# A change to a kernel

A Trainium2 kernel in Tile for eight cores. Each change is traced through the code before it is run; then its result is given, and at the end why.

## The inputs

From the reference program:

~~~python
kernel_name = 'mk_adj_resnorm_d2_adj_r2_97401a'
~~~

The reference program's inputs, by name, type and shape, before any split over the cores:

~~~text
x: bfloat16 [8, 1024, 384]
adj: bfloat16 [8, 1024, 1024]
L0_gnn_Wq: bfloat16 [384, 384]
L0_gnn_Wk: bfloat16 [384, 384]
L0_gnn_Wv: bfloat16 [384, 384]
L0_gnn_bv: bfloat16 [384]
L0_gnn_Wo: bfloat16 [384, 384]
L0_gnn_bo: bfloat16 [384]
L1_gnn_Wq: bfloat16 [384, 384]
L1_gnn_Wk: bfloat16 [384, 384]
L1_gnn_Wv: bfloat16 [384, 384]
L1_gnn_bv: bfloat16 [384]
L1_gnn_Wo: bfloat16 [384, 384]
L1_gnn_bo: bfloat16 [384]
~~~

## The kernel

This version passes the check below.

~~~python
import concourse.bass as bass
from concourse import mybir
from concourse.masks import make_identity
AF = mybir.ActivationFunctionType
OP = mybir.AluOpType
BF = mybir.dt.bfloat16
F32 = mybir.dt.float32
NTOK, D, H = 1024, 384, 12
SCALE = D ** -0.5
EPS = 1e-5
PE_BIAS = (0,)
POOL_MUL = (7,)
RANKS = ("core_a", "core_b", "hbm")
def input_shard_spec():
    return {"x": (RANKS, None, None), "adj": (RANKS, None, None)}
def kernel(tc, ins, outs):
    nc = tc.nc
    out = outs[0]
    from contextlib import ExitStack
    with ExitStack() as es:
        cp = es.enter_context(tc.tile_pool(name="const", bufs=1))
        pp = es.enter_context(tc.tile_pool(name="pring", bufs=10))
        ep = es.enter_context(tc.tile_pool(name="every", bufs=2))
        wp = es.enter_context(tc.tile_pool(name="work", bufs=2))
        ps_s = es.enter_context(tc.tile_pool(name="ps_s", bufs=3, space=bass.MemoryType.PSUM))
        ps_o = es.enter_context(tc.tile_pool(name="ps_o", bufs=1, space=bass.MemoryType.PSUM))
        xT0 = cp.tile([128, 3, NTOK], BF, name="xT0")
        xT1 = xT0
        xn0 = cp.tile([128, 8, D], BF, name="xn0")
        xn1 = cp.tile([128, 8, D], BF, name="xn1")
        adjT = cp.tile([128, 8, NTOK], BF, name="adjT")
        W = {}
        x = ins["x"]
        adj = ins["adj"]
        for l in range(2):
            for n in ("Wq", "Wk", "Wv", "Wo"):
                W[n, l] = cp.tile([128, 3, D], BF, name=f"{n}{l}")
        def loadw(n, l, lo=0, hi=D):
            nc.sync.dma_start_transpose(out=W[n, l][:, :, lo:hi], in_=ins[f"L{l}_gnn_{n}"][lo:hi, :])
        def loadx(c):
            nc.sync.dma_start_transpose(out=xT0[:, :, c * 512:(c + 1) * 512], in_=x[0, c * 512:(c + 1) * 512, :])
        def loada(c, k0, k1):
            nc.sync.dma_start_transpose(out=adjT[:, k0:k1, c * 512:(c + 1) * 512],
                                        in_=adj[0, c * 512:(c + 1) * 512, k0 * 128:k1 * 128])
        loadw("Wq", 0, 0, 128)
        loadw("Wk", 0, 0, 128)
        loadx(0)
        loada(0, 0, 4)
        loadw("Wv", 0)
        loadx(1)
        loada(0, 4, 8)
        loadw("Wq", 0, 128, 384)
        loadw("Wk", 0, 128, 384)
        loada(1, 0, 8)
        loadw("Wo", 0)
        for n in ("Wq", "Wk", "Wv", "Wo"):
            loadw(n, 1)
        nc.sync.dma_start(out=xn0[:], in_=x[0].rearrange("(a p) d -> p a d", p=128))
        bvt, cpad = {}, {}
        for l in range(2):
            bvt[l] = cp.tile([128, 3], BF, name=f"bv{l}")
            nc.scalar.dma_start(out=bvt[l][:], in_=ins[f"L{l}_gnn_bv"].rearrange("(a p) -> p a", p=128))
        bo = cp.tile([1, 2, D], BF, name="bo")
        for l in range(2):
            nc.scalar.dma_start(out=bo[:, l, :], in_=ins[f"L{l}_gnn_bo"].rearrange("(a p) -> a p", a=1))
        ident = cp.tile([128, 128], BF, name="ident")
        ident2 = cp.tile([128, 128], BF, name="ident2")
        make_identity(nc, ident[:])
        nc.gpsimd.tensor_scalar(ident2[:], ident[:], 2.0, 0.0, OP.mult, OP.add)
        idb = [ident2, ident]
        ones = cp.tile([128, 128], BF, name="ones")
        nc.gpsimd.memset(ones[:], 1.0)
        sel = cp.tile([128, 128], BF, name="sel")
        nc.gpsimd.memset(sel[:], 0.0)
        nc.gpsimd.memset(sel[0:1, :], 1.0)
        half = cp.tile([128, 4], F32, name="half")
        nc.gpsimd.memset(half[:], -0.5)
        for l in range(2):
            cpad[l] = cp.tile([128, D], BF, name=f"cpad{l}")
            nc.gpsimd.memset(cpad[l][:], 0.0)
        qT = cp.tile([128, 3, NTOK], BF, name="qT")
        kT = cp.tile([128, 2, 3, NTOK], BF, name="kT")
        V = cp.tile([128, 2, 8, D], BF, name="V")
        OT = cp.tile([128, 3, NTOK], BF, name="OT")
        EK = [kt for kt in range(8) if kt not in PE_BIAS]
        E = cp.tile([128, 2, len(EK), NTOK], BF, name="E")
        mine = xn0
        def stile():
            return ps_s.tile([128, 2, 512], F32, name="S")
        def exp_bias(kt, c):
            cs = slice(c * 512, (c + 1) * 512)
            e1 = wp.tile([128, 512], F32, name="e1")
            i = EK.index(kt)
            nc.scalar.activation(e1[:], adjT[:, kt, cs], AF.Exp)
            nc.gpsimd.tensor_tensor(E[:, 0, i, cs], e1[:], e1[:], OP.mult)
            nc.gpsimd.tensor_copy(E[:, 1, i, cs], e1[:])
        def rowbias(l):
            p = stile()[:, 0, :]
            for j in range(3):
                nc.tensor.matmul(p[0:1, 0:D], bvt[l][:, j:j + 1], W["Wo", l][:, j, :], start=(j == 0), stop=(j == 2))
            nc.vector.tensor_tensor(cpad[l][0:1, :], p[0:1, 0:D], bo[0:1, l, :], OP.add)
        def qk_proj(l, xT, g, c, act=False):
            p = stile()
            for i, wn in enumerate(("Wq", "Wk")):
                for j in range(3):
                    nc.tensor.matmul(p[:, i, :], W[wn, l][:, j, g * 128:(g + 1) * 128], xT[:, j, c * 512:(c + 1) * 512],
                                     start=(j == 0), stop=(j == 2))
            nc.vector.tensor_scalar_mul(qT[:, g, c * 512:(c + 1) * 512], p[:, 0, :], SCALE)
            if act:
                nc.scalar.copy(kT[:, l, g, c * 512:(c + 1) * 512], p[:, 1, :])
            else:
                nc.vector.tensor_copy(kT[:, l, g, c * 512:(c + 1) * 512], p[:, 1, :])
        def v_proj(l, xT, t):
            p = stile()
            for i in range(2):
                for j in range(3):
                    nc.tensor.matmul(p[:, i, 0:D], xT[:, j, (t + i) * 128:(t + i + 1) * 128], W["Wv", l][:, j, :],
                                     start=(j == 0), stop=(j == 2))
            nc.vector.tensor_copy(V[:, l, t:t + 2, :], p[:, :, 0:D])
        def scores(l, c, g, kt):
            P = pp.tile([128, 4, 512], BF, name="P")
            cs = slice(c * 512, (c + 1) * 512)
            pe = kt in PE_BIAS
            Ss = []
            for hp in range(2):
                S = stile()
                Ss.append(S)
                for i in range(2):
                    r = 32 * (2 * hp + i)
                    nc.tensor.matmul(S[:, i, :], kT[r:r + 32, l, g, kt * 128:(kt + 1) * 128],
                                     qT[r:r + 32, g, cs], start=True, stop=not pe)
            for hp in range(2):
                S = Ss[hp]
                if pe:
                    for i in range(2):
                        nc.tensor.matmul(S[:, i, :], idb[l][:], adjT[:, kt, cs], start=False, stop=True)
                Ph = P[:, 2 * hp:2 * hp + 2, :]
                nc.scalar.activation(Ph, S[:], AF.Exp)
                if not pe:
                    eng = nc.gpsimd if kt in POOL_MUL else nc.vector
                    eng.tensor_tensor(Ph, Ph, E[:, l, EK.index(kt), cs].unsqueeze(1).broadcast_to([128, 2, 512]), OP.mult)
            return P
        def av(l, g, kt, P, O, Z, first, last):
            for h in range(4):
                hh = 4 * g + h
                nc.tensor.matmul(O[32 * h:32 * h + 32, :], V[:, l, kt, hh * 32:hh * 32 + 32], P[:, h, :],
                                 start=first, stop=last, skip_group_check=True)
            for h in range(4):
                nc.tensor.matmul(Z[32 * h:32 * h + 32, :], ones[:, 0:32], P[:, h, :],
                                 start=first, stop=last, skip_group_check=True)
        def normalize(c, g, O, Z):
            T1 = wp.tile([128, 512], F32, name="T1")
            R = wp.tile([128, 16], F32, name="R")
            nc.vector.transpose(T1[:], Z[:])
            nc.vector.reciprocal(R[:], T1[:].rearrange("p (b k) -> p b k", k=32)[:, :, 0])
            T2 = wp.tile([128, 512], F32, name="T2")
            nc.vector.transpose(T2[:], R[:].unsqueeze(2).broadcast_to([128, 16, 32]))
            nc.vector.tensor_tensor(OT[:, g, c * 512:(c + 1) * 512], O[:], T2[:], OP.mult)
        LAG = 2
        def attention(l, c, order):
            done = {}
            seq = [(g, kt) for g in range(3) for kt in [k for gg, k in order if gg == g]]
            pos = 0
            cur = {}
            def drain(lag):
                nonlocal pos
                while pos < 24 and seq[pos] in done and len(done) - pos > lag:
                    g, kt = seq[pos]
                    if pos % 8 == 0:
                        cur["O"] = ps_o.tile([128, 512], F32, name="O")
                        cur["Z"] = ps_o.tile([128, 512], F32, name="Z")
                    av(l, g, kt, done[g, kt], cur["O"], cur["Z"], pos % 8 == 0, pos % 8 == 7)
                    if pos % 8 == 7:
                        normalize(c, g, cur["O"], cur["Z"])
                    pos += 1
            for g, kt in order:
                done[g, kt] = scores(l, c, g, kt)
                drain(LAG)
                yield
            drain(0)
        def finish(l, c, t, dst):
            tt = 4 * c + t
            y = stile()[:, 0, 0:D]
            for g in range(3):
                nc.tensor.matmul(y, OT[:, g, tt * 128:(tt + 1) * 128], W["Wo", l][:, g, :],
                                 start=(g == 0), stop=False)
            nc.tensor.matmul(y, ident[:], (xn0 if l == 0 else xn1)[:, tt, :], start=False, stop=False)
            nc.tensor.matmul(y, sel[:], cpad[l][:], start=False, stop=True)
            st = wp.tile([128, 6], F32, name="st")
            mv = wp.tile([128, 2], F32, name="mv")
            rs = wp.tile([128, 1], F32, name="rs")
            ve = wp.tile([128, 1], F32, name="ve")
            nc.vector.bn_stats(st[:], y)
            nc.vector.bn_aggr(mv[:], st[:])
            nc.vector.tensor_scalar_add(ve[:], mv[:, 1:2], EPS)
            nc.gpsimd.tensor_tensor(rs[:], ve[:], half[:, 0:1], OP.pow)
            nc.vector.tensor_scalar(dst, y, mv[:, 0:1], rs[:], OP.subtract, OP.mult)
        def to_xT(tt):
            p = stile()[:, 0, :].bitcast(BF)
            for j in range(3):
                nc.tensor.transpose(p[:, j * 128:(j + 1) * 128], xn1[:, tt, j * 128:(j + 1) * 128], ident[:])
            nc.vector.tensor_copy(xT1[:, :, tt * 128:(tt + 1) * 128], p[:, 0:D].rearrange("p (j k) -> p j k", j=3))
        ORD0 = [(g, kt) for g in range(3) for kt in range(8)]
        ORD1 = ([(0, kt) for kt in range(4)] + [(1, kt) for kt in range(4)] + [(0, kt) for kt in range(4, 8)]
                + [(1, kt) for kt in range(4, 8)] + [(2, kt) for kt in range(8)])
        qk_proj(0, xT0, 0, 0, act=True)
        at = attention(0, 0, ORD0)
        next(at)
        v_proj(0, xT0, 0)
        v_proj(0, xT0, 2)
        qk_proj(0, xT0, 0, 1)
        for kt in range(8):
            if kt in EK:
                exp_bias(kt, 0)
        v_proj(0, xT0, 4)
        v_proj(0, xT0, 6)
        for g in (1, 2):
            for c in range(2):
                qk_proj(0, xT0, g, c)
        for kt in range(8):
            if kt in EK:
                exp_bias(kt, 1)
        rowbias(0)
        rowbias(1)
        def run(at):
            for _ in at:
                pass
        def close0(c):
            for t in range(4):
                finish(0, c, t, xn1[:, 4 * c + t, :])
                to_xT(4 * c + t)
            for g in range(3):
                qk_proj(1, xT1, g, c)
            for t in (0, 2):
                v_proj(1, xT1, 4 * c + t)
        run(at)
        close0(0)
        run(attention(0, 1, ORD0))
        close0(1)
        every = []
        for c in range(2):
            run(attention(1, c, ORD1 if c == 0 else ORD0))
            for t in range(4):
                finish(1, c, t, mine[:, 4 * c + t, :])
            for h in range(2):
                ev = ep.tile([128, 8, 2 * D], BF, name="every")
                with tc.collective(replica_groups=[list(range(8))], shared_outs=[ev[:]], sems=1) as cc:
                    (recv,) = cc.sems
                    cc.remote_dma_broadcast_einops(ev[:], mine[:, 4 * c + 2 * h:4 * c + 2 * h + 2, :].rearrange("p t d -> p (t d)"),
                                                   remote_sem=recv, repeat="R p f -> S p R f")
                    cc.wait_inc(recv, 16, acquire=[ev[:]])
                r0 = c * 512 + h * 256
                for r in range(8):
                    eng = nc.sync if r % 2 == 0 else nc.scalar
                    eng.dma_start(out=out[r, r0:r0 + 256, :].rearrange("(t p) d -> p t d", p=128),
                                  in_=ev[:, r, :].rearrange("p (t d) -> p t d", t=2))
~~~

## The check

Each version is built for the chip and then run in the instruction-level simulator with its race detector on. The run must end, and the outputs must be finite and agree with the reference within bounds. A version can fail by a data race, a semaphore race, a deadlock, NaN or inf, wrong values, a read of memory that it has not written, or a refusal by the build. The simulator fills memory that was never written with NaN and refuses most reads of bytes that still belong to an earlier tile. Tile gives a tile its slot at its first write; tiles of one tag take their slots in the order in which the code first writes them, while other ready work may be reordered; a deadlock over slots is found when the kernel is built.

## Change 1, to the kernel above

~~~diff
--- before.py
+++ after.py
@@ -8,8 +8,8 @@
 NTOK, D, H = 1024, 384, 12
 SCALE = D ** -0.5
 EPS = 1e-5
-PE_BIAS = (0,)
-POOL_MUL = (7,)
+POOL_MUL = (6,)
+NP = 14
 RANKS = ("core_a", "core_b", "hbm")
 def input_shard_spec():
     return {"x": (RANKS, None, None), "adj": (RANKS, None, None)}
@@ -19,10 +19,11 @@
     from contextlib import ExitStack
     with ExitStack() as es:
         cp = es.enter_context(tc.tile_pool(name="const", bufs=1))
-        pp = es.enter_context(tc.tile_pool(name="pring", bufs=10))
-        ep = es.enter_context(tc.tile_pool(name="every", bufs=2))
+        pp = es.enter_context(tc.tile_pool(name="pring", bufs=NP))
+        ep = es.enter_context(tc.tile_pool(name="every", bufs=1))
         wp = es.enter_context(tc.tile_pool(name="work", bufs=2))
         ps_s = es.enter_context(tc.tile_pool(name="ps_s", bufs=3, space=bass.MemoryType.PSUM))
+        ps_m = es.enter_context(tc.tile_pool(name="ps_m", bufs=1, space=bass.MemoryType.PSUM))
         ps_o = es.enter_context(tc.tile_pool(name="ps_o", bufs=1, space=bass.MemoryType.PSUM))
         xT0 = cp.tile([128, 3, NTOK], BF, name="xT0")
         xT1 = xT0
@@ -82,48 +83,51 @@
         kT = cp.tile([128, 2, 3, NTOK], BF, name="kT")
         V = cp.tile([128, 2, 8, D], BF, name="V")
         OT = cp.tile([128, 3, NTOK], BF, name="OT")
-        EK = [kt for kt in range(8) if kt not in PE_BIAS]
-        E = cp.tile([128, 2, len(EK), NTOK], BF, name="E")
+        E1 = cp.tile([128, 8, NTOK], BF, name="E1")
+        E = [adjT, E1]
         mine = xn0
-        def stile():
-            return ps_s.tile([128, 2, 512], F32, name="S")
-        def exp_bias(kt, c):
+        def on_pe(l, c, g, kt):
+            return kt == 0 or (l == 0 and c == 0 and g == 0 and kt < 4)
+        def mtile():
+            return ps_m.tile([128, 512], F32, name="misc")
+        def exp_bias(kt, c, eng):
             cs = slice(c * 512, (c + 1) * 512)
             e1 = wp.tile([128, 512], F32, name="e1")
-            i = EK.index(kt)
             nc.scalar.activation(e1[:], adjT[:, kt, cs], AF.Exp)
-            nc.gpsimd.tensor_tensor(E[:, 0, i, cs], e1[:], e1[:], OP.mult)
-            nc.gpsimd.tensor_copy(E[:, 1, i, cs], e1[:])
+            eng.tensor_tensor(E[0][:, kt, cs], e1[:], e1[:], OP.mult)
+            nc.gpsimd.tensor_copy(E[1][:, kt, cs], e1[:])
         def rowbias(l):
-            p = stile()[:, 0, :]
+            p = mtile()
             for j in range(3):
                 nc.tensor.matmul(p[0:1, 0:D], bvt[l][:, j:j + 1], W["Wo", l][:, j, :], start=(j == 0), stop=(j == 2))
             nc.vector.tensor_tensor(cpad[l][0:1, :], p[0:1, 0:D], bo[0:1, l, :], OP.add)
-        def qk_proj(l, xT, g, c, act=False):
-            p = stile()
-            for i, wn in enumerate(("Wq", "Wk")):
-                for j in range(3):
-                    nc.tensor.matmul(p[:, i, :], W[wn, l][:, j, g * 128:(g + 1) * 128], xT[:, j, c * 512:(c + 1) * 512],
-                                     start=(j == 0), stop=(j == 2))
-            nc.vector.tensor_scalar_mul(qT[:, g, c * 512:(c + 1) * 512], p[:, 0, :], SCALE)
-            if act:
-                nc.scalar.copy(kT[:, l, g, c * 512:(c + 1) * 512], p[:, 1, :])
+        def proj(l, xT, wn, g, c, p, act=False):
+            for j in range(3):
+                nc.tensor.matmul(p, W[wn, l][:, j, g * 128:(g + 1) * 128], xT[:, j, c * 512:(c + 1) * 512],
+                                 start=(j == 0), stop=(j == 2))
+            if wn == "Wq":
+                nc.vector.tensor_scalar_mul(qT[:, g, c * 512:(c + 1) * 512], p, SCALE)
+            elif act:
+                nc.scalar.copy(kT[:, l, g, c * 512:(c + 1) * 512], p)
             else:
-                nc.vector.tensor_copy(kT[:, l, g, c * 512:(c + 1) * 512], p[:, 1, :])
+                nc.vector.tensor_copy(kT[:, l, g, c * 512:(c + 1) * 512], p)
+        def q_proj(l, xT, g, c):
+            proj(l, xT, "Wq", g, c, mtile()[:])
+        def k_proj(l, xT, g, c):
+            proj(l, xT, "Wk", g, c, mtile()[:])
         def v_proj(l, xT, t):
-            p = stile()
-            for i in range(2):
-                for j in range(3):
-                    nc.tensor.matmul(p[:, i, 0:D], xT[:, j, (t + i) * 128:(t + i + 1) * 128], W["Wv", l][:, j, :],
-                                     start=(j == 0), stop=(j == 2))
-            nc.vector.tensor_copy(V[:, l, t:t + 2, :], p[:, :, 0:D])
+            p = mtile()
+            for j in range(3):
+                nc.tensor.matmul(p[:, 0:D], xT[:, j, t * 128:(t + 1) * 128], W["Wv", l][:, j, :],
+                                 start=(j == 0), stop=(j == 2))
+            nc.vector.tensor_copy(V[:, l, t, :], p[:, 0:D])
         def scores(l, c, g, kt):
             P = pp.tile([128, 4, 512], BF, name="P")
             cs = slice(c * 512, (c + 1) * 512)
-            pe = kt in PE_BIAS
+            pe = on_pe(l, c, g, kt)
             Ss = []
             for hp in range(2):
-                S = stile()
+                S = ps_s.tile([128, 2, 512], F32, name="S")
                 Ss.append(S)
                 for i in range(2):
                     r = 32 * (2 * hp + i)
@@ -133,124 +137,182 @@
                 S = Ss[hp]
                 if pe:
                     for i in range(2):
-                        nc.tensor.matmul(S[:, i, :], idb[l][:], adjT[:, kt, cs], start=False, stop=True)
+                        nc.tensor.matmul(S[:, i, :], idb[l][:], adjT0[:, cs] if kt == 0 else adjT[:, kt, cs],
+                                         start=False, stop=True)
                 Ph = P[:, 2 * hp:2 * hp + 2, :]
                 nc.scalar.activation(Ph, S[:], AF.Exp)
                 if not pe:
                     eng = nc.gpsimd if kt in POOL_MUL else nc.vector
-                    eng.tensor_tensor(Ph, Ph, E[:, l, EK.index(kt), cs].unsqueeze(1).broadcast_to([128, 2, 512]), OP.mult)
+                    eng.tensor_tensor(Ph, Ph, E[l][:, kt, cs].unsqueeze(1).broadcast_to([128, 2, 512]), OP.mult)
             return P
-        def av(l, g, kt, P, O, Z, first, last):
+        def av(l, g, kt, P, OZ, half, first, last):
+            qs = slice(half * 256, (half + 1) * 256)
             for h in range(4):
                 hh = 4 * g + h
-                nc.tensor.matmul(O[32 * h:32 * h + 32, :], V[:, l, kt, hh * 32:hh * 32 + 32], P[:, h, :],
-                                 start=first, stop=last, skip_group_check=True)
+                nc.tensor.matmul(OZ[32 * h:32 * h + 32, 0:256], V[:, l, kt, hh * 32:hh * 32 + 32], P[:, h, qs],
+                                 start=first, stop=False, skip_group_check=True)
             for h in range(4):
-                nc.tensor.matmul(Z[32 * h:32 * h + 32, :], ones[:, 0:32], P[:, h, :],
-                                 start=first, stop=last, skip_group_check=True)
-        def normalize(c, g, O, Z):
-            T1 = wp.tile([128, 512], F32, name="T1")
-            R = wp.tile([128, 16], F32, name="R")
-            nc.vector.transpose(T1[:], Z[:])
+                nc.tensor.matmul(OZ[32 * h:32 * h + 32, 256:512], ones[:, 0:32], P[:, h, qs],
+                                 start=False, stop=last, skip_group_check=True)
+        def normalize(c, g, half, OZ):
+            T1 = wp.tile([128, 256], F32, name="T1")
+            R = wp.tile([128, 8], F32, name="R")
+            T2 = wp.tile([128, 256], F32, name="T2")
+            nc.vector.transpose(T1[:], OZ[:, 256:512])
             nc.vector.reciprocal(R[:], T1[:].rearrange("p (b k) -> p b k", k=32)[:, :, 0])
-            T2 = wp.tile([128, 512], F32, name="T2")
-            nc.vector.transpose(T2[:], R[:].unsqueeze(2).broadcast_to([128, 16, 32]))
-            nc.vector.tensor_tensor(OT[:, g, c * 512:(c + 1) * 512], O[:], T2[:], OP.mult)
-        LAG = 2
-        def attention(l, c, order):
-            done = {}
-            seq = [(g, kt) for g in range(3) for kt in [k for gg, k in order if gg == g]]
-            pos = 0
-            cur = {}
-            def drain(lag):
-                nonlocal pos
-                while pos < 24 and seq[pos] in done and len(done) - pos > lag:
-                    g, kt = seq[pos]
-                    if pos % 8 == 0:
-                        cur["O"] = ps_o.tile([128, 512], F32, name="O")
-                        cur["Z"] = ps_o.tile([128, 512], F32, name="Z")
-                    av(l, g, kt, done[g, kt], cur["O"], cur["Z"], pos % 8 == 0, pos % 8 == 7)
-                    if pos % 8 == 7:
-                        normalize(c, g, cur["O"], cur["Z"])
-                    pos += 1
-            for g, kt in order:
-                done[g, kt] = scores(l, c, g, kt)
-                drain(LAG)
-                yield
-            drain(0)
-        def finish(l, c, t, dst):
-            tt = 4 * c + t
-            y = stile()[:, 0, 0:D]
+            nc.vector.transpose(T2[:], R[:].unsqueeze(2).broadcast_to([128, 8, 32]))
+            q0 = c * 512 + half * 256
+            nc.vector.tensor_tensor(OT[:, g, q0:q0 + 256], OZ[:, 0:256], T2[:], OP.mult)
+        KT_AV = [kt for kt in range(8) if kt not in POOL_MUL] + list(POOL_MUL)
+        done = {}
+        avq = []
+        open_ = {}
+        closed = set()
+        bgq = []
+        state = dict(step=0)
+        held = {}
+        def add_av(l, c, stream):
             for g in range(3):
-                nc.tensor.matmul(y, OT[:, g, tt * 128:(tt + 1) * 128], W["Wo", l][:, g, :],
-                                 start=(g == 0), stop=False)
-            nc.tensor.matmul(y, ident[:], (xn0 if l == 0 else xn1)[:, tt, :], start=False, stop=False)
+                if g in stream:
+                    avq.extend((l, c, g, kt, (0, 1)) for kt in KT_AV)
+                else:
+                    avq.extend((l, c, g, kt, (h,)) for h in range(2) for kt in KT_AV)
+        def emit_av(cap, lag):
+            n = 0
+            while avq and n < cap:
+                l, c, g, kt, halves = avq[0]
+                if (l, c, g, kt) not in done or state["step"] - done[l, c, g, kt][1] < lag:
+                    break
+                first, last = kt == KT_AV[0], kt == KT_AV[-1]
+                if first and n and len(halves) == 1:
+                    break
+                avq.pop(0)
+                P = done[l, c, g, kt][0]
+                for h in halves:
+                    if first:
+                        open_[l, c, g, h] = (ps_m if len(halves) == 2 and h == 1 else ps_o).tile(
+                            [128, 512], F32, name="misc" if len(halves) == 2 and h == 1 else "OZ")
+                    if len(halves) == 2:
+                        held[l, c, g] = not last
+                    av(l, g, kt, P, open_[l, c, g, h], h, first, last)
+                    n += 1
+                    if last:
+                        normalize(c, g, h, open_.pop((l, c, g, h)))
+                        closed.add((l, c, g, h))
+                if last and len(halves) == 1:
+                    break
+        def emit_bg(k):
+            while bgq and k > 0 and bgq[0][0]() and not any(held.values()):
+                bgq.pop(0)[1]()
+                k -= 1
+        def steps(l, c, order, cap=3, lag=2, bg=1):
+            for n, (g, kt) in enumerate(order):
+                done[l, c, g, kt] = (scores(l, c, g, kt), state["step"])
+                state["step"] += 1
+                emit_av(cap, lag)
+                emit_bg(bg(n) if callable(bg) else bg)
+        def chunk_done(l, c):
+            return lambda: all((l, c, g, h) in closed for g in range(3) for h in range(2))
+        ysb = {}
+        def finish_mm(l, tt):
+            p = mtile()
+            y = p[:, 0:D]
+            ts_ = slice(tt * 128, (tt + 1) * 128)
+            for g in range(3):
+                nc.tensor.matmul(y, OT[:, g, ts_], W["Wo", l][:, g, :], start=(g == 0), stop=False)
             nc.tensor.matmul(y, sel[:], cpad[l][:], start=False, stop=True)
+            ys = wp.tile([128, D], F32, name="ys")
+            nc.vector.tensor_tensor(ys[:], y, (xn0 if l == 0 else xn1)[:, tt, :], OP.add)
+            return ys
+        def finish(l, tt, dst):
+            ys = finish_mm(l, tt)
             st = wp.tile([128, 6], F32, name="st")
             mv = wp.tile([128, 2], F32, name="mv")
             rs = wp.tile([128, 1], F32, name="rs")
             ve = wp.tile([128, 1], F32, name="ve")
-            nc.vector.bn_stats(st[:], y)
+            nc.vector.bn_stats(st[:], ys[:])
             nc.vector.bn_aggr(mv[:], st[:])
             nc.vector.tensor_scalar_add(ve[:], mv[:, 1:2], EPS)
             nc.gpsimd.tensor_tensor(rs[:], ve[:], half[:, 0:1], OP.pow)
-            nc.vector.tensor_scalar(dst, y, mv[:, 0:1], rs[:], OP.subtract, OP.mult)
+            nc.vector.tensor_scalar(dst[:, tt, :], ys[:], mv[:, 0:1], rs[:], OP.subtract, OP.mult)
         def to_xT(tt):
-            p = stile()[:, 0, :].bitcast(BF)
+            pb = mtile()[:].bitcast(BF)
             for j in range(3):
-                nc.tensor.transpose(p[:, j * 128:(j + 1) * 128], xn1[:, tt, j * 128:(j + 1) * 128], ident[:])
-            nc.vector.tensor_copy(xT1[:, :, tt * 128:(tt + 1) * 128], p[:, 0:D].rearrange("p (j k) -> p j k", j=3))
+                nc.tensor.transpose(pb[:, j * 128:(j + 1) * 128], xn1[:, tt, j * 128:(j + 1) * 128], ident[:])
+            nc.vector.tensor_copy(xT1[:, :, tt * 128:(tt + 1) * 128],
+                                  pb[:, 0:D].rearrange("p (j k) -> p j k", j=3))
+        def close0(c):
+            cond = chunk_done(0, c)
+            fs = [lambda t=t: finish(0, 4 * c + t, xn1) for t in range(4)]
+            fs += [lambda t=t: to_xT(4 * c + t) for t in range(4)]
+            fs += [lambda g=g: k_proj(1, xT1, g, c) for g in range(2)]
+            fs += [lambda t=t: v_proj(1, xT1, 4 * c + t) for t in range(4)]
+            fs += [lambda: k_proj(1, xT1, 2, c)]
+            fs += [lambda g=g: q_proj(1, xT1, g, c) for g in range(3)]
+            bgq.extend((cond, f) for f in fs)
+        coll = {}
+        def send(i):
+            ev = ep.tile([128, 8, 2 * D], BF, name="every")
+            stk = ExitStack()
+            cc = stk.enter_context(tc.collective(replica_groups=[list(range(8))], shared_outs=[ev[:]], sems=1))
+            (recv,) = cc.sems
+            cc.remote_dma_broadcast_einops(ev[:], mine[:, 2 * i:2 * i + 2, :].rearrange("p t d -> p (t d)"),
+                                           remote_sem=recv, repeat="R p f -> S p R f")
+            coll[i] = (ev, stk, cc, recv)
+        def store(i):
+            ev, stk, cc, recv = coll.pop(i)
+            cc.wait_inc(recv, 16, acquire=[ev[:]])
+            stk.close()
+            for r in range(8):
+                eng = nc.sync if (r % 2 == 0 or i < 2) else nc.scalar
+                eng.dma_start(out=out[r, i * 256:(i + 1) * 256, :].rearrange("(t p) d -> p t d", p=128),
+                              in_=ev[:, r, :].rearrange("p (t d) -> p t d", t=2))
         ORD0 = [(g, kt) for g in range(3) for kt in range(8)]
         ORD1 = ([(0, kt) for kt in range(4)] + [(1, kt) for kt in range(4)] + [(0, kt) for kt in range(4, 8)]
                 + [(1, kt) for kt in range(4, 8)] + [(2, kt) for kt in range(8)])
-        qk_proj(0, xT0, 0, 0, act=True)
-        at = attention(0, 0, ORD0)
-        next(at)
-        v_proj(0, xT0, 0)
-        v_proj(0, xT0, 2)
-        qk_proj(0, xT0, 0, 1)
-        for kt in range(8):
-            if kt in EK:
-                exp_bias(kt, 0)
-        v_proj(0, xT0, 4)
-        v_proj(0, xT0, 6)
-        for g in (1, 2):
+        always = lambda: True
+        adjT0 = adjT[:, 0, :]
+        for l in range(2):
             for c in range(2):
-                qk_proj(0, xT0, g, c)
-        for kt in range(8):
-            if kt in EK:
-                exp_bias(kt, 1)
-        rowbias(0)
-        rowbias(1)
-        def run(at):
-            for _ in at:
-                pass
-        def close0(c):
-            for t in range(4):
-                finish(0, c, t, xn1[:, 4 * c + t, :])
-                to_xT(4 * c + t)
-            for g in range(3):
-                qk_proj(1, xT1, g, c)
-            for t in (0, 2):
-                v_proj(1, xT1, 4 * c + t)
-        run(at)
-        close0(0)
-        run(attention(0, 1, ORD0))
-        close0(1)
-        every = []
-        for c in range(2):
-            run(attention(1, c, ORD1 if c == 0 else ORD0))
-            for t in range(4):
-                finish(1, c, t, mine[:, 4 * c + t, :])
-            for h in range(2):
-                ev = ep.tile([128, 8, 2 * D], BF, name="every")
-                with tc.collective(replica_groups=[list(range(8))], shared_outs=[ev[:]], sems=1) as cc:
-                    (recv,) = cc.sems
-                    cc.remote_dma_broadcast_einops(ev[:], mine[:, 4 * c + 2 * h:4 * c + 2 * h + 2, :].rearrange("p t d -> p (t d)"),
-                                                   remote_sem=recv, repeat="R p f -> S p R f")
-                    cc.wait_inc(recv, 16, acquire=[ev[:]])
-                r0 = c * 512 + h * 256
-                for r in range(8):
-                    eng = nc.sync if r % 2 == 0 else nc.scalar
-                    eng.dma_start(out=out[r, r0:r0 + 256, :].rearrange("(t p) d -> p t d", p=128),
-                                  in_=ev[:, r, :].rearrange("p (t d) -> p t d", t=2))
+                add_av(l, c, () if (l, c) == (1, 0) else (2,))
+        with tc.manual_schedule(engines={mybir.EngineType.PE}):
+            p0 = ps_s.tile([128, 2, 512], F32, name="S")
+            proj(0, xT0, "Wq", 0, 0, p0[:, 0, :])
+            proj(0, xT0, "Wk", 0, 0, p0[:, 1, :], act=True)
+            for kt in range(4, 8):
+                exp_bias(kt, 0, nc.vector)
+            bgq.extend((always, f) for f in
+                       [lambda: k_proj(0, xT0, 0, 1)] + [lambda t=t: v_proj(0, xT0, t) for t in range(8)])
+            for g in (1, 2):
+                bgq.append((always, lambda g=g: k_proj(0, xT0, g, 0)))
+                bgq.append((always, lambda g=g: q_proj(0, xT0, g, 0)))
+                bgq.append((always, lambda g=g: k_proj(0, xT0, g, 1)))
+                if g == 1:
+                    bgq.extend((always, lambda kt=kt: exp_bias(kt, 0, nc.gpsimd)) for kt in range(1, 4))
+            bgq.extend((always, lambda g=g: q_proj(0, xT0, g, 1)) for g in range(3))
+            bgq.extend((always, lambda l=l: rowbias(l)) for l in range(2))
+            bgq.extend((always, lambda kt=kt: exp_bias(kt, 1, nc.gpsimd)) for kt in range(1, 8))
+            steps(0, 0, ORD0, bg=lambda n: 2)
+            close0(0)
+            steps(0, 1, ORD0, bg=lambda n: 1 + n % 2)
+            assert not bgq
+            close0(1)
+            steps(1, 0, ORD1, bg=lambda n: 3 if n < 8 else 1)
+            assert not bgq
+            cond = chunk_done(1, 0)
+            bgq.extend((cond, lambda t=t: finish(1, t, mine)) for t in range(4))
+            bgq.append((cond, lambda: send(0)))
+            bgq.extend([(cond, lambda: None)] * 5)
+            bgq.append((cond, lambda: store(0)))
+            bgq.append((cond, lambda: send(1)))
+            steps(1, 1, ORD0)
+            emit_bg(99)
+            emit_av(99, 0)
+            emit_av(99, 0)
+            assert not avq and not bgq
+            store(1)
+            for i in (2, 3):
+                finish(1, 2 * i, mine)
+                finish(1, 2 * i + 1, mine)
+                send(i)
+                store(i)
~~~

### Trace

1. The diff, in order.
 - Constants: `PE_BIAS` goes, `POOL_MUL = (6,)`, `NP = 14`.
 - Pools: tag P has 14 slots, tag every has 1, and a new PSUM pool `ps_m` has one slot of tag misc.
 - E: the 7-block `E` becomes `E = [adjT, E1]`, so layer 0's factor overwrites adjT. `on_pe` decides which tiles take the bias by matmul.
 - Projections move to one-bank misc tiles.
 - `av`/`normalize`: O and Z share one bank, in half chunks of 256 queries.
 - New queues `avq` and `bgq`, with `held`.
 - `finish` adds the residual on VectorE through a new `ys`.
 - Collectives split into `send` and `store`. PE runs under `manual_schedule`.

2. Space. PSUM: S is 2 banks x 3 = 6, misc 1, OZ 1, which makes 8 of 8. SBUF per partition: E 28 KiB becomes E1 16 KiB, P 40 becomes 56 KiB, every 24 becomes 12 KiB, T1/T2 lose 4 KiB, ys adds 3 KiB. The net is about 9 KiB less. Closed.

3. Shared bank. For first kt, `av` issues four O matmuls with `start=first` at partitions 32h, columns 0:256, then four Z matmuls with `start=False`, columns 256:512. Is Z added onto stale data? The Trainium skill's PSUM page says a `first_mm` matmul clears the bits of the whole 2 KiB bank on the quadrants it writes, and a matmul without it overwrites where the bit is clear. O of h clears quadrant h alone, and Z of every h follows it, so Z overwrites at first kt and accumulates later. All eight matmuls use 128 rows, so no two row tiles meet in the bank. O never has `stop`; that page says `last_mm` changes nothing, and `skip_group_check=True` stands on both.

4. `normalize`: T1 is [128,256], R [128,8], T2 reads an 8 x 32 broadcast, 256 columns. T1 column 32b of partition 32h+i holds Z of query 32b+i; T2 puts the reciprocal back at that query. OT's slice starts at `c * 512 + half * 256`, 256 wide. The parameter `half` shadows the tile only inside `av` and `normalize`; `finish` reads the tile.

5. Can adjT be read raw after it was overwritten? In the first chunk, `on_pe` reads raw kt 0..3 at steps 0..3. The bgq order is: 0 k_proj, 1-8 v_proj, 9-11 g=1, 12-14 `exp_bias(1..3, 0)`, 15-17 g=2, 18-20 q_proj of c=1, 21-22 rowbias, 23-29 `exp_bias(1..7, 1)`. Two go per step, so items 12-14 are traced at steps 6 and 7, after the raw reads and before g=1's kt=1 at step 9. kt 4..7 of c=0 are done before step 0. Chunk c=1 uses raw kt=0 only, which no exp_bias writes. E1 block 0 is never written and never read.

6. Are other operands written first? k_proj(0,1) is item 0 at step 0, needed at step 4. v_proj(t) is item t+1, traced at step (t+1)//2; AV of kt comes no earlier than step kt+1. k/q of g=1 come at steps 4-5, needed at 8; g=2 at 7-8, needed at 16. All 30 items are out by step 14.

7. AV by hand, chunk (0,0), lag 2, cap 3, order 0,1,2,3,4,5,7,6. g0 h0: one kt per step at steps 1..6, none at 7, then kt 7 and 6 at step 8. g0 h1: steps 9, 10, 11. g1 h0: 12, 13, 14, 16; h1: 17, 18, 19. g2, both halves: kt 0,1 at step 20, 2,3 at 21, 4,5 at 22, none at 23, and 7,6 at the next chunk's step 0. `held` is then cleared. Chunk (0,1) repeats this.

8. Can `held` strand background work? close0(0) has 18 items, ready at step 0 of (0,1), at 1 or 2 a step: finished at step 11, before holding starts at 20. close0(1) has 18 at three a step: finished at step 5 of (1,0). In (1,0), layer-1 k for c=1 arrives at steps 2, 3 and 4, needed from step 8; V blocks 4..7 at steps 3 and 4, needed at 9. In (1,1), chunk (1,0) closes at step 3; its 12 items run at steps 3..14. So `emit_bg(99)` finds an empty queue although held is true there, and `emit_av(99, 0)` drains the last two entries. All asserts hold.

9. Does misc deadlock? Each background function writes its misc tile and reads it out before the next; g2's h1 holds misc only while `not any(held.values())` blocks the rest. OZ is normalized before the next first write. No cycle.

10. P slots in (1,0), where ORD1 stretches lifetimes. Positions: g0 kt 0-3 at 0-3, g1 kt 0-3 at 4-7, g0 kt 4-7 at 8-11, g1 kt 4-7 at 12-15. h0 of g0: kt 0..3 at steps 1-4, kt 4 at 9, 5 at 10, 7 and 6 at 12. h1 starts at step 13, after that step's scores. So at step 13's scores P tiles 0..13 are live: 14 of 14. The previous chunk's last tiles were consumed at step 0. Then kt 0,1,2 free three slots before step 14.

11. A strict ring would be worse: tile 18 would want tile 4's slot, whose last AV is traced at step 19. Slots come from a free pool, however, and at step 18 only 11 tiles are live (g1's eight and g2's three, itself included), g0's eight having gone by step 15. Closed by the pool being one of free slots.

12. Layer turnover: `to_xT` overwrites xT0 chunk 0 during (0,1), after the projections of step 5-10 in (0,0). q_proj(1, g, c) writes qT's chunk c after that chunk's layer-0 scores. kT and V have an l index. `mine` is xn0; layer 1's residual reads xn1, so nothing reads the overwritten xn0 as input.

13. `finish`: `ys` adds one PSUM and one SBUF input on VectorE. The PSUM page limits VectorE to one PSUM tensor input, which this meets. The GpSimd operands of exp_bias and pow are all SBUF.

14. Collectives with one every slot: send(1) is traced after store(0), which holds all eight reading DMAs; send(2) after store(1). One collective is open at a time. The passing code also reuses slots across cores at its third send, so reuse relies on the same ready signal. Send(1) reads mine tiles 2-3 while finish writes 4-7: disjoint. The context now stays open over scores and AV; whether it admits other work is not in the printed lines, and the Trainium skill does not say.

15. Weighing: no printed line yields a fault. The riskiest new access is P's fourteenth live tile at step 13 of (1,0), closed by `NP = 14` and the h1 AVs traced in that step. The long-open collective is the remaining doubt. The forecast is a pass.

Verdict before the run: it passes the check (chance of passing: 75 in 100).

### Result

The version passed the check.

## Why change 1 passed

A near version deadlocked:

~~~text
concourse.bass_interp.DeadlockException: Deadlock detected!
Tile misc_1736 (needed by I-1737, InstMatmult from kernel.py::106) is waiting for a slot of tag 'misc' (without tag= or offset=, a tile's tag is its name) of pool 'ps_m' (bufs=1); all of that tag's slots are held by misc_1711.
If the tiles on a line above must be live at the same time, raise bufs= for their tag or give some of them another tag.
Core 0, ins I-1738, InstMatmult from kernel.py::106 deadlocked waiting for instruction I-1737, InstMatmult from kernel.py::106 to start in instruction I-1738
[cut]
~~~

From that version to this one:

~~~diff
--- before.py
+++ after.py
@@ -171,4 +171,5 @@
         bgq = []
         state = dict(step=0)
+        held = {}
         def add_av(l, c, stream):
             for g in range(3):
@@ -192,4 +193,6 @@
                         open_[l, c, g, h] = (ps_m if len(halves) == 2 and h == 1 else ps_o).tile(
                             [128, 512], F32, name="misc" if len(halves) == 2 and h == 1 else "OZ")
+                    if len(halves) == 2:
+                        held[l, c, g] = not last
                     av(l, g, kt, P, open_[l, c, g, h], h, first, last)
                     n += 1
@@ -200,5 +203,5 @@
                     break
         def emit_bg(k):
-            while bgq and k > 0 and bgq[0][0]():
+            while bgq and k > 0 and bgq[0][0]() and not any(held.values()):
                 bgq.pop(0)[1]()
                 k -= 1
@@ -272,5 +275,5 @@
         for l in range(2):
             for c in range(2):
-                add_av(l, c, (2,) if c == 1 else ())
+                add_av(l, c, () if (l, c) == (1, 0) else (2,))
         with tc.manual_schedule(engines={mybir.EngineType.PE}):
             p0 = ps_s.tile([128, 2, 512], F32, name="S")
@@ -292,9 +295,9 @@
             steps(0, 0, ORD0, bg=lambda n: 2)
             close0(0)
-            steps(0, 1, ORD0, bg=lambda n: 1 if n < 21 else 0)
-            emit_bg(99)
+            steps(0, 1, ORD0, bg=lambda n: 1 + n % 2)
+            assert not bgq
             close0(1)
-            steps(1, 0, ORD1, bg=lambda n: 2 if n < 8 else 1)
-            emit_bg(99)
+            steps(1, 0, ORD1, bg=lambda n: 3 if n < 8 else 1)
+            assert not bgq
             cond = chunk_done(1, 0)
             bgq.extend((cond, lambda t=t: finish(1, t, mine)) for t in range(4))
~~~

Most fragile is the single `misc` slot of `ps_m`, because g2's second half accumulates in it across several steps while projections and `finish` want the same slot. `emit_av` sets `held[l, c, g] = not last`, and `emit_bg` goes on only while `not any(held.values())` is true, so no background matmul can be traced between that accumulator's first and last matmuls.

PE is under `manual_schedule`, so a matmul waiting for the slot stands ahead of the AV matmuls that would free it.

The near version shows this. There (0,0) does not stream g2 and closes at step 3 of (0,1). The 18 `close0(0)` items then run one a step, at steps 3 to 20. At step 20 `emit_av` opens g2's misc tile, and `emit_bg` still emits the last `q_proj`. After `misc_1711` come 24 matmuls (8 for kt 0, 16 for kt 1), ending at 1735, and then `misc_1736`: this fits the message. The message names only line 106, the matmul of `proj`, which `q_proj` and `k_proj` share; the count of steps is what makes it this `q_proj`.

Here the new `add_av` closes (0,0) at step 0 of (0,1), and `1 + n % 2` finishes the 18 items at step 11, well before step 20. The rule is from the code and the message.

On a chip. No chip run of this version is shown, and a pass in the simulator leaves that open.

The trace in hindsight. The forecast was right. Steps 7 to 9 decided it, with the held window at steps 20 to 23 and `bgq` empty before it. Two minor wordings are false. Step 1, "Projections move to one-bank misc tiles": the first Q and K projections use `p0 = ps_s.tile(...)`, tag S. Step 9, "Each background function writes its misc tile": `exp_bias`, `send`, `store` and `lambda: None` write none. Neither changes the outcome. The recounted P slots (14 of 14 at step 13), the 30 first items (done by step 14) and the 9 KiB saving hold. Step 14 left open whether the collective context may span other work; the pass settles that for the simulator only. Step 11 rested on slots being taken from a free pool.

To carry over. When a long-lived PSUM accumulator shares a one-slot tag with queued background work under a manual PE order, walk the steps to check that no background tile of that tag is emitted between the accumulator's first and last matmul, and that the queue still drains.
